# Pacing of the embedding-row gathers on the GpSimd queue: waits on earlier gathers, and the place of the Gram wait

A Trainium2 kernel in raw Bass, reviewed for correctness before it was run.

## The reference

~~~python
import numpy as np
import jax
import jax.numpy as jnp
def _softmax(x, axis=-1):
    return jax.nn.softmax(x, axis=axis)
def _gelu(x):
    return jax.nn.gelu(x, approximate=True)
def _silu(x):
    return jax.nn.silu(x)
def _sigmoid(x):
    return jax.nn.sigmoid(x)
def _layernorm(x, axis=-1, eps=1e-05):
    m = jnp.mean(x, axis=axis, keepdims=True)
    v = jnp.var(x, axis=axis, keepdims=True)
    return (x - m) / jnp.sqrt(v + eps)
def _scatter_add(tgt, idx, src, axis=0):
    return tgt.at[idx].add(src)
def _segment_sum(src, seg, n):
    return jax.ops.segment_sum(src, seg, n)
kernel_name = 'mk_dlrm_tower_d1_rec_r8_2a03e6'
def setup_inputs(seed: int=0):
    np.random.seed(seed)
    _w = jnp.asarray
    def _rec_inputs():
        import jax
        import jax.numpy as jnp
        _tk = jax.random.key(seed)
        ids = jnp.stack([jax.random.randint(jax.random.fold_in(_tk, 200 + f), (2048,), 0, v, jnp.int32) for f, v in enumerate([1000, 1000, 125000, 1000, 12500, 1250, 1000, 12500, 1000, 1000, 1250, 1250, 1000, 1000, 1250, 1000, 1250, 1000, 1000, 1250, 1250, 12500, 1250, 1000, 12500, 1000])], axis=1)
        tbl_0 = 0.05 * jax.random.normal(jax.random.fold_in(_tk, 500 + 0), (1000, 128), jnp.float32)
        tbl_1 = 0.05 * jax.random.normal(jax.random.fold_in(_tk, 500 + 1), (1000, 128), jnp.float32)
        tbl_2 = 0.05 * jax.random.normal(jax.random.fold_in(_tk, 500 + 2), (125000, 128), jnp.float32)
        tbl_3 = 0.05 * jax.random.normal(jax.random.fold_in(_tk, 500 + 3), (1000, 128), jnp.float32)
        tbl_4 = 0.05 * jax.random.normal(jax.random.fold_in(_tk, 500 + 4), (12500, 128), jnp.float32)
        tbl_5 = 0.05 * jax.random.normal(jax.random.fold_in(_tk, 500 + 5), (1250, 128), jnp.float32)
        tbl_6 = 0.05 * jax.random.normal(jax.random.fold_in(_tk, 500 + 6), (1000, 128), jnp.float32)
        tbl_7 = 0.05 * jax.random.normal(jax.random.fold_in(_tk, 500 + 7), (12500, 128), jnp.float32)
        tbl_8 = 0.05 * jax.random.normal(jax.random.fold_in(_tk, 500 + 8), (1000, 128), jnp.float32)
        tbl_9 = 0.05 * jax.random.normal(jax.random.fold_in(_tk, 500 + 9), (1000, 128), jnp.float32)
        tbl_10 = 0.05 * jax.random.normal(jax.random.fold_in(_tk, 500 + 10), (1250, 128), jnp.float32)
        tbl_11 = 0.05 * jax.random.normal(jax.random.fold_in(_tk, 500 + 11), (1250, 128), jnp.float32)
        tbl_12 = 0.05 * jax.random.normal(jax.random.fold_in(_tk, 500 + 12), (1000, 128), jnp.float32)
        tbl_13 = 0.05 * jax.random.normal(jax.random.fold_in(_tk, 500 + 13), (1000, 128), jnp.float32)
        tbl_14 = 0.05 * jax.random.normal(jax.random.fold_in(_tk, 500 + 14), (1250, 128), jnp.float32)
        tbl_15 = 0.05 * jax.random.normal(jax.random.fold_in(_tk, 500 + 15), (1000, 128), jnp.float32)
        tbl_16 = 0.05 * jax.random.normal(jax.random.fold_in(_tk, 500 + 16), (1250, 128), jnp.float32)
        tbl_17 = 0.05 * jax.random.normal(jax.random.fold_in(_tk, 500 + 17), (1000, 128), jnp.float32)
        tbl_18 = 0.05 * jax.random.normal(jax.random.fold_in(_tk, 500 + 18), (1000, 128), jnp.float32)
        tbl_19 = 0.05 * jax.random.normal(jax.random.fold_in(_tk, 500 + 19), (1250, 128), jnp.float32)
        tbl_20 = 0.05 * jax.random.normal(jax.random.fold_in(_tk, 500 + 20), (1250, 128), jnp.float32)
        tbl_21 = 0.05 * jax.random.normal(jax.random.fold_in(_tk, 500 + 21), (12500, 128), jnp.float32)
        tbl_22 = 0.05 * jax.random.normal(jax.random.fold_in(_tk, 500 + 22), (1250, 128), jnp.float32)
        tbl_23 = 0.05 * jax.random.normal(jax.random.fold_in(_tk, 500 + 23), (1000, 128), jnp.float32)
        tbl_24 = 0.05 * jax.random.normal(jax.random.fold_in(_tk, 500 + 24), (12500, 128), jnp.float32)
        tbl_25 = 0.05 * jax.random.normal(jax.random.fold_in(_tk, 500 + 25), (1000, 128), jnp.float32)
        _rk = jax.random.fold_in(_tk, 7)
        r_dense_features = 7.22013e-05 + 1.00017 * jax.random.normal(jax.random.fold_in(_rk, 101), (2048, 128), jnp.float32)
        W_top1 = 0.0456912 * jax.random.normal(jax.random.fold_in(_tk, 801), (479, 512), jnp.float32)
        W_top2 = 0.0441942 * jax.random.normal(jax.random.fold_in(_tk, 802), (512, 256), jnp.float32)
        W_top3 = 0.0625 * jax.random.normal(jax.random.fold_in(_tk, 803), (256, 1), jnp.float32)
        b_top1 = jnp.zeros((512,), jnp.float32)
        b_top2 = jnp.zeros((256,), jnp.float32)
        return (r_dense_features, ids, tbl_0, tbl_1, tbl_2, tbl_3, tbl_4, tbl_5, tbl_6, tbl_7, tbl_8, tbl_9, tbl_10, tbl_11, tbl_12, tbl_13, tbl_14, tbl_15, tbl_16, tbl_17, tbl_18, tbl_19, tbl_20, tbl_21, tbl_22, tbl_23, tbl_24, tbl_25, W_top1, b_top1, W_top2, b_top2, W_top3)
    r_dense_features, ids, tbl_0, tbl_1, tbl_2, tbl_3, tbl_4, tbl_5, tbl_6, tbl_7, tbl_8, tbl_9, tbl_10, tbl_11, tbl_12, tbl_13, tbl_14, tbl_15, tbl_16, tbl_17, tbl_18, tbl_19, tbl_20, tbl_21, tbl_22, tbl_23, tbl_24, tbl_25, W_top1, b_top1, W_top2, b_top2, W_top3 = _rec_inputs()
    def _L0_rec_setup():
        import jax, jax.numpy as jnp
        import numpy as np
        FEATURE_NUM = 27
        key = jax.random.key(seed)
        k1, k2 = jax.random.split(key)
        B, N, D = (8192, FEATURE_NUM - 1, 128)
        dense_features = jax.random.normal(k1, (B, D), dtype=jnp.float32)
        sparse_features = jax.random.normal(k2, (B, N, D), dtype=jnp.float32)
        return {'dense_features': dense_features, 'sparse_features': sparse_features}
    _L0_rec_all = _L0_rec_setup()
    _L0_rec_in = {k: v for k, v in _L0_rec_all.items() if k in ()}
    del _L0_rec_all
    return {'r_dense_features': r_dense_features, 'ids': ids, 'tbl_0': tbl_0, 'tbl_1': tbl_1, 'tbl_2': tbl_2, 'tbl_3': tbl_3, 'tbl_4': tbl_4, 'tbl_5': tbl_5, 'tbl_6': tbl_6, 'tbl_7': tbl_7, 'tbl_8': tbl_8, 'tbl_9': tbl_9, 'tbl_10': tbl_10, 'tbl_11': tbl_11, 'tbl_12': tbl_12, 'tbl_13': tbl_13, 'tbl_14': tbl_14, 'tbl_15': tbl_15, 'tbl_16': tbl_16, 'tbl_17': tbl_17, 'tbl_18': tbl_18, 'tbl_19': tbl_19, 'tbl_20': tbl_20, 'tbl_21': tbl_21, 'tbl_22': tbl_22, 'tbl_23': tbl_23, 'tbl_24': tbl_24, 'tbl_25': tbl_25, 'W_top1': W_top1, 'b_top1': b_top1, 'W_top2': W_top2, 'b_top2': b_top2, 'W_top3': W_top3}
def reference(r_dense_features, ids, tbl_0, tbl_1, tbl_2, tbl_3, tbl_4, tbl_5, tbl_6, tbl_7, tbl_8, tbl_9, tbl_10, tbl_11, tbl_12, tbl_13, tbl_14, tbl_15, tbl_16, tbl_17, tbl_18, tbl_19, tbl_20, tbl_21, tbl_22, tbl_23, tbl_24, tbl_25, W_top1, b_top1, W_top2, b_top2, W_top3):
    import jax
    import jax.numpy as jnp
    def _L0_rec_ref(dense_features, sparse_features):
        import jax, jax.numpy as jnp
        import numpy as np
        FEATURE_NUM = 27
        combined = jnp.concatenate([dense_features[:, None, :], sparse_features], axis=1)
        interactions = jnp.einsum('bfd,bgd->bfg', combined, combined)
        iu, ju = jnp.triu_indices(FEATURE_NUM, k=1)
        return interactions[:, iu, ju]
    e = jnp.stack([tbl_0[ids[:, 0]], tbl_1[ids[:, 1]], tbl_2[ids[:, 2]], tbl_3[ids[:, 3]], tbl_4[ids[:, 4]], tbl_5[ids[:, 5]], tbl_6[ids[:, 6]], tbl_7[ids[:, 7]], tbl_8[ids[:, 8]], tbl_9[ids[:, 9]], tbl_10[ids[:, 10]], tbl_11[ids[:, 11]], tbl_12[ids[:, 12]], tbl_13[ids[:, 13]], tbl_14[ids[:, 14]], tbl_15[ids[:, 15]], tbl_16[ids[:, 16]], tbl_17[ids[:, 17]], tbl_18[ids[:, 18]], tbl_19[ids[:, 19]], tbl_20[ids[:, 20]], tbl_21[ids[:, 21]], tbl_22[ids[:, 22]], tbl_23[ids[:, 23]], tbl_24[ids[:, 24]], tbl_25[ids[:, 25]]], axis=1)
    z = _L0_rec_ref(r_dense_features, e)
    z = z.reshape(z.shape[0], -1)
    h = jnp.concatenate([z, r_dense_features], axis=1)
    h = jnp.maximum(h @ W_top1 + b_top1, 0.0)
    h = jnp.maximum(h @ W_top2 + b_top2, 0.0)
    y = h @ W_top3
    return y
_drawn_inputs = setup_inputs
def setup_inputs(seed=0):
    import zlib
    import numpy as np
    out = dict(_drawn_inputs(seed))
    spreads = {'b_top1': (0.0, 0.1), 'b_top2': (0.0, 0.1)}
    factors = {}
    for name, (base, spread) in spreads.items():
        noise = np.random.default_rng([zlib.crc32(name.encode()), seed]).standard_normal(out[name].shape)
        drawn = base * np.exp(spread * noise) if base else spread * noise
        out[name] = jnp.asarray(drawn.astype(out[name].dtype))
    for name, factor in factors.items():
        out[name] = (out[name] * factor).astype(out[name].dtype)
    return out
~~~

## The kernel before

This version passed the check below.

~~~python
import concourse.bass as bass
from concourse import mybir
from contextlib import ExitStack
NUM_HOT = 13
def dlrm_tower(nc, ids, dense, tables, ident, hot_ids, hot_tables, hot_rows, w1, b1, w2, b2, w3, out):
    fp32 = mybir.dt.float32
    fp32r = mybir.dt.float32r
    i16 = mybir.dt.int16
    i32 = mybir.dt.int32
    ALU = mybir.AluOpType
    ACT = mybir.ActivationFunctionType
    P = 128
    TILES = ids.shape[1]
    TURNS = TILES // 2
    NC = len(tables)
    NH = len(hot_tables)
    NR = NC + 1
    NF = NR + NH
    D = dense.shape[2]
    NJ = NF - 1
    HALF_K = 16
    SB = 2 * P
    HP_ROWS, HC = hot_rows.shape
    SLOTS = 3
    AHEAD = 4
    N1, N2 = w1.shape[1], w2.shape[1]
    C1, C2 = N1 // P, N2 // P
    PIECES, FILL = pair_pieces(NF)
    ZC = len(FILL)
    ZP = max(FILL)
    MOVED = 16 * len(PIECES)
    RELUS = C1 + C2
    GROUPS = [list(range(g, min(g + 4, NR))) for g in range(0, NR, 4)]
    NG = len(GROUPS)
    IDS_A = SLOTS
    HOT = [list(range(f, min(f + 2, NH))) for f in range(0, NH, 2)]
    assert NG == 4 and len(HOT) == 7 and C1 == 4 and C2 == 2
    TILE0 = [("hot", 0), ("hot", 1), ("rows", 0, 0), ("hot", 2), ("rows", 0, 1), ("rows", 0, 2), ("hot", 3),
             ("rows", 0, 3), ("hot", 4), ("hot", 5), ("hot", 6)]
    TILE1 = [("rows", 1, g) for g in range(NG)]
    UNITS = TILE0 + TILE1
    U = len(UNITS)
    BANKS = 3
    assert U % BANKS == 0
    STEPS = (TILE0[:7] + [("round_pairs",)] + TILE0[7:] + [("layer", "1a"), ("gram", 0)] + TILE1[:1]
             + [("layer", "1b")] + TILE1[1:3] + [("dense",)] + TILE1[3:] + [("layer", "2"), ("gram", 1), ("layer", "3")])
    ctx = ExitStack()
    with ctx:
        def sb(name, shape, dt=fp32):
            return ctx.enter_context(nc.sbuf_tensor(name, shape, dt))
        def sem(name):
            return ctx.enter_context(nc.semaphore(name))
        base = nc.sbuf_base
        lows = sb("lows", [P, NH * HC * D + (ZC + 1) * N1])
        hot_raw = lows[:, 0:NH * HC * D].rearrange("p (f c d) -> p f c d", f=NH, c=HC)
        w1_raw = lows[:, NH * HC * D:].rearrange("p (c n) -> p c n", n=N1)
        at = (base + 31) // 32 * 32
        hot_lo = nc.alloc_sbuf_tensor_at("hot_lo", [P, NH, HC, D], fp32r, offset=at)
        w1_lo = nc.alloc_sbuf_tensor_at("w1_lo", [P, ZC + 1, N1], fp32r, offset=at + NH * HC * D * 4)
        idx = sb("idx", [P, TILES, NC], i32)
        rows = sb("rows", [P, NR, D])
        feats = sb("feats", [D, 2, P, NF])
        dense_hi = sb("dense_hi", [D, SB], fp32r)
        dense_lo = sb("dense_lo", [D, SB], fp32r)
        gram = sb("gram", [P, NJ * P])
        pairs = sb("pairs", [P, ZC, SB])
        pairs_lo = pairs[:, :, :].bitcast(fp32r)
        pairs_hi = sb("pairs_hi", [P, ZC, SB], fp32r)
        h1 = sb("h1", [P, C1, SB])
        h2 = h1[:, 0:C2, :]
        ident_sb = sb("ident_sb", [P, P])
        w1_hi = sb("w1_hi", [P, ZC + 1, N1], fp32r)
        w2_sb = sb("w2_sb", [P, C1, N2])
        w3_sb = sb("w3_sb", [P, C2])
        b1_sb = sb("b1_sb", [P, C1])
        b2_sb = sb("b2_sb", [P, C2])
        hot_hi = sb("hot_hi", [P, NH, HC, D], fp32r)
        onehot = [sb(f"onehot{n}", [P, HC, SB], fp32r) for n in range(SLOTS)]
        hot_rows_sb = sb("hot_rows_sb", [P, HC])
        ids_b = sb("ids_b", [P, NH, SB], i16)
        y = gram[64:65, 0:TURNS * SB]
        psum = ctx.enter_context(nc.psum_tensor("psum", [P, 8, 512], fp32))
        FP, ROWS_P, GP, HP = (0, 1, 2), 3, (4, 5), (6, 7)
        LAST = (HP[0], FP[0], HP[1], FP[1])
        idx_in = sem("idx_in")
        dense_in = [sem(f"dense_in{t}") for t in range(2)]
        gathered = [[sem(f"gathered{t}_{g}") for g in range(NG)] for t in range(2)]
        raw_in = [sem(f"raw_in{f}") for f in range(NH)]
        ids_in = [sem(f"ids_in{n}") for n in range(2)]
        hot_rows_in = sem("hot_rows_in")
        ident_in = sem("ident_in")
        weights_in = sem("weights_in")
        raw_w1_in = sem("raw_w1_in")
        w1_rounded = sem("w1_rounded")
        w1_split = sem("w1_split")
        zeroed = sem("zeroed")
        pairs_rounded = sem("pairs_rounded")
        pairs_split = sem("pairs_split")
        dense_rounded = sem("dense_rounded")
        dense_split = sem("dense_split")
        hot_rounded = sem("hot_rounded")
        hot_split = sem("hot_split")
        row_numbers = sem("row_numbers")
        compared = sem("compared")
        hot_done = sem("hot_done")
        rows_done = sem("rows_done")
        feats_out = sem("feats_out")
        gram_done = [sem(f"gram_done{h}") for h in range(2)]
        gram_out = [sem(f"gram_out{h}") for h in range(2)]
        pairs_in = [sem(f"pairs_in{t}") for t in range(2)]
        mlp_a = sem("mlp_a")
        mlp_b = sem("mlp_b")
        relu_out = sem("relu_out")
        y_out = sem("y_out")
        stored = sem("stored")
        block = ctx.enter_context(nc.Block())
        def place(*unit):
            n = UNITS.index(unit)
            return n, FP[n % BANKS]
        def wait_feats(eng, s, *unit):
            eng.wait_ge(feats_out, U * s + place(*unit)[0] + 1)
        def wait_rows(eng, s, t, g):
            eng.wait_ge(rows_done, 2 * NG * s + NG * t + g + 1)
        def wait_rows_free(eng, s, t, g):
            if t == 1:
                wait_rows(eng, s, 0, g)
            elif s > 0:
                wait_rows(eng, s - 1, 1, g)
        def copy_gram(eng, copy, h, s, t, first):
            dst = gram[0:NJ, :].rearrange("i (j q h k) -> i j q h k", j=NJ, q=4, h=2)
            if t == 1:
                eng.wait_ge(pairs_in[0], MOVED * (s + 1))
            elif not first:
                eng.wait_ge(pairs_in[1], MOVED * s)
            eng.wait_ge(gram_done[h], 2 * s + t + 1)
            for q in range(4):
                copy(dst[:, :, q, h, :],
                     psum[32 * q:32 * q + NJ, GP[h], 0:HALF_K * NJ].rearrange(
                         "i (k j) -> i j k", j=NJ)).then_inc(gram_out[h], 1)
        def move_pairs(eng, t, pieces):
            for c, p0, n, j0, w in pieces:
                eng.dma_start(pairs[p0:p0 + n * w, c, t * P:(t + 1) * P],
                              gram[0:n, (j0 - 1) * P:(j0 - 1 + w) * P].rearrange(
                                  "i (j b) -> i j b", j=w)).then_inc(pairs_in[t], 16)
        LAST_HERE = PIECES[0::2]
        LAST_ACT = PIECES[1::2]
        @block.sync
        def _(sp):
            def load_ids(s, part):
                a, b = ((0, IDS_A), (IDS_A, NH))[part]
                if s > 0:
                    sp.wait_ge(compared, NH * (s - 1) + b)
                sp.dma_start(ids_b[:, a:b, :].rearrange("p f b -> p (f b)"),
                             hot_ids[s:s + 1, a * SB:b * SB].to_broadcast([P, (b - a) * SB])).then_inc(
                                 ids_in[part], 16)
            def load_dense(s, t):
                wait_rows_free(sp, s, t, 0)
                sp.dma_start(rows[:, 0, :], dense[2 * s + t, :, :]).then_inc(dense_in[t], 16)
            def wait_gram(s, t):
                if s == 0 and t == 0:
                    sp.wait_ge(zeroed, 1)
                elif t == 0:
                    sp.wait_ge(mlp_b, 2 * s - 1)
                for h in range(2):
                    sp.wait_ge(gram_out[h], 4 * (2 * s + t + 1))
            def load_table(f):
                src = hot_tables[f].rearrange("(p c) d -> p c d", c=HC)
                for a, b in ((0, 112), (112, HP_ROWS)):
                    sp.dma_start(hot_raw[a:b, f, :, :], src[a:b, :, :]).then_inc(raw_in[f], 16)
            sp.dma_start(hot_rows_sb[0:HP_ROWS, :], hot_rows).then_inc(hot_rows_in, 16)
            sp.dma_start(idx[:, :, :], ids).then_inc(idx_in, 16)
            sp.dma_start(ident_sb[:, :], ident).then_inc(ident_in, 16)
            load_ids(0, 0)
            load_table(0)
            load_table(1)
            load_table(2)
            load_dense(0, 0)
            load_table(3)
            load_ids(0, 1)
            for f in range(4, NH):
                load_table(f)
            sp.dma_start(w1_raw, w1.rearrange("(c p) n -> p c n", p=P)).then_inc(raw_w1_in, 16)
            sp.dma_start(w2_sb[:, :, :], w2.rearrange("(c p) n -> p c n", p=P)).then_inc(weights_in, 16)
            sp.dma_start(w3_sb[:, :], w3).then_inc(weights_in, 16)
            sp.dma_start(b1_sb[:, :], b1).then_inc(weights_in, 16)
            sp.dma_start(b2_sb[:, :], b2).then_inc(weights_in, 16)
            for s in range(TURNS):
                load_dense(s, 1)
                if s + 1 < TURNS:
                    load_ids(s + 1, 0)
                wait_gram(s, 0)
                move_pairs(sp, 0, PIECES)
                if s + 1 < TURNS:
                    load_ids(s + 1, 1)
                    load_dense(s + 1, 0)
                wait_gram(s, 1)
                move_pairs(sp, 1, PIECES if s + 1 < TURNS else LAST_HERE)
            sp.wait_ge(y_out, TURNS)
            sp.dma_start(out, y).then_inc(stored, 16)
            sp.wait_ge(stored, 16)
        @block.gpsimd
        def _(pool):
            pool.wait_ge(idx_in, 16)
            for s in range(TURNS):
                for t in range(2):
                    if s > 0 and t == 0:
                        pool.wait_ge(gram_done[1], 2 * s)
                    for g, features in enumerate(GROUPS):
                        wait_rows_free(pool, s, t, g)
                        for f in features:
                            if f > 0:
                                pool.indirect_dma_start(
                                    out=rows[:, f, :], out_offset=None, in_=tables[f - 1],
                                    in_offset=bass.IndirectOffsetOnAxis(ap=idx[:, 2 * s + t, f - 1:f], axis=0),
                                ).then_inc(gathered[t][g], 16)
        @block.vector
        def _(dve):
            def copy(o, x):
                return nc.vector.tensor_copy(o, x)
            def rest(f):
                dve.wait_ge(hot_rounded, f + 1)
                nc.vector.tensor_tensor(hot_lo[0:HP_ROWS, f, :, :].rearrange("p c d -> p (c d)"),
                                        hot_raw[0:HP_ROWS, f, :, :].rearrange("p c d -> p (c d)"),
                                        hot_hi[0:HP_ROWS, f, :, :].rearrange("p c d -> p (c d)").bitcast(fp32),
                                        ALU.subtract).then_inc(hot_split, 1)
            def compare(s, f, first):
                if f == 0 or f == IDS_A:
                    dve.wait_ge(ids_in[f // IDS_A], 16 * (s + 1))
                if f >= SLOTS:
                    dve.wait_ge(hot_done, NH * s + f - SLOTS + 1)
                elif not first:
                    dve.wait_ge(hot_done, NH * (s - 1) + (NH - 1 - (NH - 1 - f) % SLOTS) + 1)
                nc.vector.tensor_tensor(
                    onehot[f % SLOTS][0:HP_ROWS, :, :],
                    ids_b[0:HP_ROWS, f:f + 1, :].to_broadcast([HP_ROWS, HC, SB]),
                    psum[0:HP_ROWS, ROWS_P, 0:HC].rearrange("p (c o) -> p c o", o=1).to_broadcast(
                        [HP_ROWS, HC, SB]),
                    ALU.is_equal).then_inc(compared, 1)
            def rest_of_pairs(s):
                dve.wait_ge(pairs_rounded, s + 1)
                nc.vector.tensor_tensor(pairs_lo[0:ZP, :, :].rearrange("p c b -> p (c b)"),
                                        pairs[0:ZP, :, :].rearrange("p c b -> p (c b)"),
                                        pairs_hi[0:ZP, :, :].rearrange("p c b -> p (c b)").bitcast(fp32),
                                        ALU.subtract).then_inc(pairs_split, 1)
            def rest_of_dense(s):
                dve.wait_ge(dense_rounded, s + 1)
                nc.vector.tensor_tensor(dense_lo[:, :],
                                        feats[:, :, :, 0].rearrange("d t n -> d (t n)"),
                                        dense_hi[:, :].bitcast(fp32),
                                        ALU.subtract).then_inc(dense_split, 1)
            def turn(s, first, last):
                for f in range(SLOTS, NH):
                    compare(s, f, first)
                    if first:
                        rest(f)
                if first:
                    dve.wait_ge(w1_rounded, 1)
                    nc.vector.tensor_tensor(w1_lo[:, :, :].rearrange("p c n -> p (c n)"),
                                            w1_raw.rearrange("p c n -> p (c n)"),
                                            w1_hi[:, :, :].rearrange("p c n -> p (c n)").bitcast(fp32),
                                            ALU.subtract).then_inc(w1_split, 1)
                else:
                    rest_of_pairs(s - 1)
                if not last:
                    compare(s + 1, 0, False)
                copy_gram(dve, copy, 1, s, 0, first)
                if not last:
                    compare(s + 1, 1, False)
                    compare(s + 1, 2, False)
                rest_of_dense(s)
                copy_gram(dve, copy, 1, s, 1, first)
            nc.vector.memset(pairs[:, :, :], 0.0).then_inc(zeroed, 1)
            dve.wait_ge(row_numbers, 1)
            for f in range(SLOTS):
                compare(0, f, True)
                rest(f)
            turn(0, True, False)
            with dve.Fori(1, TURNS - 1) as s:
                turn(s, False, False)
            turn(TURNS - 1, False, True)
            rest_of_pairs(TURNS - 1)
        @block.scalar
        def _(act):
            def copy(o, x):
                return nc.scalar.activation(o, x, ACT.Copy)
            def round_hot(f):
                act.wait_ge(raw_in[f], 32)
                copy(hot_hi[0:HP_ROWS, f, :, :].rearrange("p c d -> p (c d)"),
                     hot_raw[0:HP_ROWS, f, :, :].rearrange("p c d -> p (c d)")).then_inc(hot_rounded, 1)
            def round_w1():
                act.wait_ge(raw_w1_in, 16)
                copy(w1_hi[:, :, :].rearrange("p c n -> p (c n)"),
                     w1_raw.rearrange("p c n -> p (c n)")).then_inc(w1_rounded, 1)
            def round_pairs(s):
                for t in range(2):
                    act.wait_ge(pairs_in[t], MOVED * (s + 1))
                copy(pairs_hi[0:ZP, :, :].rearrange("p c b -> p (c b)"),
                     pairs[0:ZP, :, :].rearrange("p c b -> p (c b)")).then_inc(pairs_rounded, 1)
            def copy_hot(s, u):
                n, bank = place("hot", u)
                a, w = HOT[u][0], len(HOT[u])
                act.wait_ge(hot_done, NH * s + a + w)
                copy(feats[:, :, :, NR + a:NR + a + w].rearrange("d t n f -> d (t n) f"),
                     psum[:, bank, 0:w * SB].rearrange("d (f n) -> d n f", f=w)).then_inc(feats_out, 1)
            def copy_rows(s, t, g, first):
                n, bank = place("rows", t, g)
                w = len(GROUPS[g])
                wait_rows(act, s, t, g)
                if g == 0 and not first:
                    act.wait_ge(dense_split, s)
                copy(feats[:, t, :, 4 * g:4 * g + w],
                     psum[:, bank, 0:w * P].rearrange("d (f n) -> d n f", f=w)).then_inc(feats_out, 1)
            def round_dense(s):
                for t in range(2):
                    wait_feats(act, s, "rows", t, 0)
                copy(dense_hi[:, :], feats[:, :, :, 0].rearrange("d t n -> d (t n)")).then_inc(dense_rounded, 1)
            def relu(dst, bias, bank, chunks):
                for n, c in enumerate(chunks):
                    nc.scalar.activation(dst[:, c, :], psum[:, bank, n * SB:(n + 1) * SB], ACT.Relu,
                                         bias=bias[:, c:c + 1]).then_inc(relu_out, 1)
            def last_layer1(s):
                for c in range(C1):
                    act.wait_ge((mlp_a, mlp_b)[c // 2], 2 * s + 1)
                    nc.scalar.activation(h1[:, c, :], psum[:, LAST[c], 0:SB], ACT.Relu,
                                         bias=b1_sb[:, c:c + 1]).then_inc(relu_out, 1)
            def layer1a(s):
                act.wait_ge(mlp_a, 2 * s + 1)
                relu(h1, b1_sb, HP[0], (0, 1))
            def layer1b(s):
                act.wait_ge(mlp_b, 2 * s + 1)
                relu(h1, b1_sb, HP[1], (2, 3))
            def layer2(s):
                act.wait_ge(mlp_a, 2 * s + 2)
                relu(h2, b2_sb, HP[0], (0, 1))
            def layer3(s):
                act.wait_ge(mlp_b, 2 * s + 2)
                copy(y[:, bass.ds(s * SB, SB)], psum[0:1, HP[1], 0:SB]).then_inc(y_out, 1)
            layers = {"1a": layer1a, "1b": layer1b, "2": layer2, "3": layer3}
            def turn(s, first):
                for kind, *n in STEPS:
                    if kind == "hot":
                        copy_hot(s, *n)
                        if first:
                            for f in (2 * n[0] + AHEAD, 2 * n[0] + AHEAD + 1):
                                if f < NH:
                                    round_hot(f)
                            if n[0] == len(HOT) - 1:
                                round_w1()
                    elif kind == "rows":
                        copy_rows(s, *n, first)
                    elif kind == "gram":
                        copy_gram(act, copy, 0, s, *n, first)
                    elif kind == "dense":
                        round_dense(s)
                    elif kind == "round_pairs" and not first:
                        round_pairs(s - 1)
                    elif kind == "layer" and not first:
                        layers[n[0]](s - 1)
            act.wait_ge(hot_rows_in, 16)
            copy(psum[0:HP_ROWS, ROWS_P, 0:HC], hot_rows_sb[0:HP_ROWS, :]).then_inc(row_numbers, 1)
            for f in range(AHEAD):
                round_hot(f)
            turn(0, True)
            act.wait_ge(weights_in, 16 * 4)
            with act.Fori(1, TURNS) as s:
                turn(s, False)
            for h in range(2):
                act.wait_ge(gram_out[h], 8 * TURNS)
            move_pairs(act, 1, LAST_ACT)
            round_pairs(TURNS - 1)
            last_layer1(TURNS - 1)
            layer2(TURNS - 1)
            layer3(TURNS - 1)
        @block.tensor
        def _(pe):
            def wait_bank(s, n):
                if not (isinstance(s, int) and U * s + n < BANKS):
                    pe.wait_ge(feats_out, U * s + n - BANKS + 1)
            def hot(s, u, first):
                n, bank = place("hot", u)
                wait_bank(s, n)
                for f in HOT[u]:
                    pe.wait_ge(compared, NH * s + f + 1)
                    for part in (hot_hi, hot_lo):
                        if first:
                            pe.wait_ge(hot_rounded if part is hot_hi else hot_split, f + 1)
                        for c in range(HC):
                            mm = nc.tensor.matmul(psum[:, bank, (f % 2) * SB:(f % 2 + 1) * SB],
                                                  part[0:HP_ROWS, f, c, :],
                                                  onehot[f % SLOTS][0:HP_ROWS, c, :],
                                                  start=(part is hot_hi and c == 0),
                                                  stop=(part is hot_lo and c == HC - 1))
                    mm.then_inc(hot_done, 1)
            def transposes(s, t, g):
                n, bank = place("rows", t, g)
                if g == 0:
                    pe.wait_ge(dense_in[t], 16 * (s + 1))
                pe.wait_ge(gathered[t][g], 16 * sum(f > 0 for f in GROUPS[g]) * (s + 1))
                wait_bank(s, n)
                for m, f in enumerate(GROUPS[g]):
                    mm = nc.tensor.transpose(psum[:, bank, m * P:(m + 1) * P], rows[:, f, :], ident_sb[:, :])
                mm.then_inc(rows_done, 1)
            def grams(s, t, first):
                wait_feats(pe, s, *(TILE0, TILE1)[t][-1])
                for h in range(2):
                    if not (first and t == 0):
                        pe.wait_ge(gram_out[h], 4 * (2 * s + t))
                    for k in range(HALF_K):
                        for q in range(4):
                            n = 32 * q + HALF_K * h + k
                            mm = nc.tensor.matmul(psum[32 * q:32 * q + NJ, GP[h], k * NJ:(k + 1) * NJ],
                                                  feats[:, t, n, 0:NJ], feats[:, t, n, 1:NF],
                                                  start=True, stop=True)
                    mm.then_inc(gram_done[h], 1)
            def layer1_piece(o, c, n):
                z = (n - 1) % (ZC + 1)
                if n == 0:
                    rows_in, x_hi, x_lo = D, dense_hi[:, :], dense_lo[:, :]
                else:
                    rows_in, x_hi, x_lo = FILL[z], pairs_hi[0:FILL[z], z, :], pairs_lo[0:FILL[z], z, :]
                w_hi, w_lo = (w[0:rows_in, z, c * P:(c + 1) * P] for w in (w1_hi, w1_lo))
                nc.tensor.matmul(o, w_hi, x_hi, start=(n == 0), stop=False)
                nc.tensor.matmul(o, w_hi, x_lo, start=False, stop=False)
                return nc.tensor.matmul(o, w_lo, x_hi, start=False, stop=(n == ZC))
            def layer1(half, done):
                for c in (2 * half, 2 * half + 1):
                    for n in range(ZC + 1):
                        mm = layer1_piece(psum[:, HP[half], (c % 2) * SB:(c % 2 + 1) * SB], c, n)
                mm.then_inc(done, 1)
            def last_layer1(s):
                pe.wait_ge(dense_split, s + 1)
                pe.wait_ge(relu_out, RELUS * s)
                pe.wait_ge(y_out, s)
                pe.wait_ge(feats_out, U * (s + 1))
                for c in range(C1):
                    layer1_piece(psum[:, LAST[c], 0:SB], c, 0)
                pe.wait_ge(pairs_split, s + 1)
                for c in range(C1):
                    for n in range(1, ZC + 1):
                        mm = layer1_piece(psum[:, LAST[c], 0:SB], c, n)
                    if c % 2 == 1:
                        mm.then_inc((mlp_a, mlp_b)[c // 2], 1)
            def layer1a(s):
                pe.wait_ge(pairs_split, s + 1)
                pe.wait_ge(dense_split, s + 1)
                pe.wait_ge(w1_split, 1)
                if not (isinstance(s, int) and s == 0):
                    pe.wait_ge(relu_out, RELUS * s)
                layer1(0, mlp_a)
            def layer1b(s):
                if not (isinstance(s, int) and s == 0):
                    pe.wait_ge(y_out, s)
                layer1(1, mlp_b)
            def layer2(s):
                pe.wait_ge(relu_out, RELUS * s + 2)
                for m in range(C2):
                    for c in range(C1):
                        if m == 0 and c > 1:
                            pe.wait_ge(relu_out, RELUS * s + c + 1)
                        mm = nc.tensor.matmul(psum[:, HP[0], m * SB:(m + 1) * SB],
                                              w2_sb[:, c, m * P:(m + 1) * P], h1[:, c, :],
                                              start=(c == 0), stop=(c == C1 - 1))
                mm.then_inc(mlp_a, 1)
            def layer3(s):
                pe.wait_ge(relu_out, RELUS * (s + 1))
                for m in range(C2):
                    mm = nc.tensor.matmul(psum[0:1, HP[1], 0:SB], w3_sb[:, m:m + 1], h2[:, m, :],
                                          start=(m == 0), stop=(m == C2 - 1))
                mm.then_inc(mlp_b, 1)
            layers = {"1a": layer1a, "1b": layer1b, "2": layer2, "3": layer3}
            def turn(s, first):
                for kind, *n in STEPS:
                    if kind == "hot":
                        hot(s, *n, first)
                    elif kind == "rows":
                        transposes(s, *n)
                    elif kind == "gram":
                        grams(s, *n, first)
                    elif kind == "layer" and not first:
                        layers[n[0]](s - 1)
            pe.wait_ge(ident_in, 16)
            turn(0, True)
            pe.wait_ge(weights_in, 16 * 4)
            with pe.Fori(1, TURNS) as s:
                turn(s, False)
            last_layer1(TURNS - 1)
            layer2(TURNS - 1)
            layer3(TURNS - 1)
def pair_pieces(nf):
    blocks, top = [], nf - 1
    while top > 0:
        w = min(3, top)
        blocks.append((top, top - w + 1, w))
        top -= w
    size = [n * w for n, _, w in blocks]
    def place(fill, at):
        if at == len(blocks):
            return []
        for c in range(len(fill)):
            if fill[c] + size[at] <= 128:
                rest = place(fill[:c] + [fill[c] + size[at]] + fill[c + 1:], at + 1)
                if rest is not None:
                    return [c] + rest
        return None
    chunks = -(-sum(size) // 128)
    while (placed := place([0] * chunks, 0)) is None:
        chunks += 1
    fill, pieces = [0] * chunks, []
    for c, (n, j0, w) in zip(placed, blocks):
        pieces.append((c, fill[c], n, j0, w))
        fill[c] += n * w
    return pieces, fill
def kernel(**inputs):
    import numpy as np
    import concourse.bacc as bacc
    from concourse.bass_utils import run_bass_kernel_spmd
    ids = np.asarray(inputs["ids"])
    dense = np.asarray(inputs["r_dense_features"])
    w1 = np.asarray(inputs["W_top1"])
    tables = [np.asarray(inputs[f"tbl_{f}"]) for f in range(ids.shape[1])]
    batch, d = dense.shape
    nf = len(tables) + 1
    hot = [f for f, x in enumerate(tables) if x.shape[0] == 1000][:NUM_HOT]
    cold = [f for f in range(len(tables)) if f not in hot]
    order = [0] + [f + 1 for f in cold + hot]
    def by_tile(a):
        return a.reshape(batch // 128, 128, -1)
    pieces, fill = pair_pieces(nf)
    rows = np.full((len(fill) + 1, 128), -1)
    row_of = {(i, j): n for n, (i, j) in enumerate(zip(*np.triu_indices(nf, 1)))}
    for c, p0, n, j0, w in pieces:
        for i in range(n):
            for j in range(j0, j0 + w):
                if i < j:
                    rows[c, p0 + w * i + j - j0] = row_of[tuple(sorted((order[i], order[j])))]
    rows[-1, :d] = len(row_of) + np.arange(d)
    padded = np.concatenate([w1, np.zeros((1, w1.shape[1]), w1.dtype)])
    arrays = {
        "ids": by_tile(ids)[:, :, cold].transpose(1, 0, 2),
        "dense": by_tile(dense),
        "ident": np.eye(128, dtype=np.float32),
        "hot_ids": np.ascontiguousarray(ids[:, hot].T).view(np.int16)[:, 0::2].reshape(
            len(hot), batch // 256, 256).transpose(1, 0, 2).reshape(batch // 256, -1),
        "hot_rows": np.arange(1000, dtype=np.float32).reshape(125, 8),
        "w1": padded[rows.ravel()],
        "b1": np.asarray(inputs["b_top1"]).reshape(-1, 128).T,
        "w2": np.asarray(inputs["W_top2"]),
        "b2": np.asarray(inputs["b_top2"]).reshape(-1, 128).T,
        "w3": np.asarray(inputs["W_top3"]).reshape(-1, 128).T,
    }
    for f, x in enumerate(tables):
        arrays[f"table{f}"] = x
    arrays = {k: np.ascontiguousarray(v) for k, v in arrays.items()}
    nc = bacc.Bacc("TRN2", target_bir_lowering=False, num_devices=1, dynamic_dma_scratch_size=8192)
    ap = {k: nc.dram_tensor(k, v.shape, mybir.dt.from_np(v.dtype), kind="ExternalInput").ap()
          for k, v in arrays.items()}
    out = nc.dram_tensor("out", (1, batch), mybir.dt.float32, kind="ExternalOutput").ap()
    dlrm_tower(nc, ap["ids"], ap["dense"], [ap[f"table{f}"] for f in cold], ap["ident"], ap["hot_ids"],
               [ap[f"table{f}"] for f in hot], ap["hot_rows"],
               ap["w1"], ap["b1"], ap["w2"], ap["b2"], ap["w3"], out)
    r = run_bass_kernel_spmd(nc, [arrays], core_ids=[0])
    return r.results[0]["out"].reshape(batch, 1)
~~~

## The change

The change paces the indirect gathers that GpSimd issues, so that only a short tail of earlier gathers is still in flight when the next group is queued. From turn 1 on, each group except group 0 of t = 1 first waits until all but one of the previous group's gathers have landed. The wait on `gram_done[1]` moves from before group 0 to before group 1, so a new turn's first gathers can start while the previous turn's Gram products finish. Buffers and arithmetic stay as they were.

~~~diff
--- before.py
+++ after.py
@@ -199,15 +199,22 @@
             sp.dma_start(out, y).then_inc(stored, 16)
             sp.wait_ge(stored, 16)
         @block.gpsimd
         def _(pool):
+            def wait_landed(s, t, g):
+                if g > 0:
+                    pool.wait_ge(gathered[t][g - 1], 16 * (sum(f > 0 for f in GROUPS[g - 1]) * (s + 1) - 1))
+                elif t == 0:
+                    pool.wait_ge(gathered[1][NG - 1], 16 * (len(GROUPS[NG - 1]) * s - 1))
             pool.wait_ge(idx_in, 16)
             for s in range(TURNS):
                 for t in range(2):
-                    if s > 0 and t == 0:
-                        pool.wait_ge(gram_done[1], 2 * s)
                     for g, features in enumerate(GROUPS):
                         wait_rows_free(pool, s, t, g)
+                        if s > 0:
+                            wait_landed(s, t, g)
+                        if s > 0 and t == 0 and g == 1:
+                            pool.wait_ge(gram_done[1], 2 * s)
                         for f in features:
                             if f > 0:
                                 pool.indirect_dma_start(
                                     out=rows[:, f, :], out_offset=None, in_=tables[f - 1],
~~~

## The check

The check is the build for the chip, then a run in the instruction-level simulator with its race detector on. The run must end, and the outputs must be finite and agree with the reference within bounds. The ways it can end:

A. it passes
B. a data race: two accesses to the same memory (SBUF, PSUM or DRAM) that nothing orders, a PSUM bank conflict among them
C. a semaphore race: a wait that different increments can meet, or an increment or clear that is not ordered with a wait and can change what the wait sees
D. deadlock or hang: instructions wait on each other for ever, whether the build finds the cycle, the simulator stops, or the run times out
E. NaN or inf turns up in an output or on the way
F. wrong values: finite, but they differ from the reference by more than the check allows
G. a read of memory that was never written or still holds another tile's data, or an access out of bounds
H. the build refuses the kernel: no space, an operand or instruction that the hardware rules do not allow, or a check of the builder such as low-precision accumulation
I. the chip stops the program with an error

## The review, before the run

Only the GpSimd stream changes, so the questions are what orders its writes to `rows`, whether its new waits can be met, and what those waits mean.

**Counts.** With 13 hot tables, `NC` = 13 and `NR` = 14. `GROUPS` is [0..3], [4..7], [8..11], [12,13], holding 3, 4, 4 and 2 gathers. `TURNS` = 8 and the Python loop is unrolled, so every `s` is an int.
- For g > 0 the threshold is `16 * (n * (s + 1) - 1)`. At s = 1 that is 80 for group 0 (total 96) and 112 for groups 1 and 2 (total 128).
- For g = 0, t = 0 the wait is on `gathered[1][3]` at `16 * (2 * s - 1)`, which is 16 at s = 1 (total 32).
- For g = 0, t = 1 there is no new wait.

Every threshold lies below what Pool has already issued, so no wait needs a gather issued after it.

**Deadlock.** `gram_done[1] >= 2 * s` needs both Grams of turn s-1. They depend on gathers, copies and pair moves of turn s-1 and earlier, and on nothing in Pool's turn s. Moving the wait behind group 0 closes no cycle.

**Data in `rows`.** The old Gram wait did not protect this buffer. Group (s,0,g) is guarded by `wait_rows(eng, s - 1, 1, g)` and group (s,1,g) by `wait_rows(eng, s, 0, g)`. Both still precede the gathers, and `rows_done` comes from PE's last transpose of the group. PE still reads only after the full count `16 * sum(f > 0 ...) * (s + 1)`. `idx` is loaded once and awaited. An early group 0 therefore overwrites only transposed rows.

**Reuse of `gathered`.** The next turn's increments on one semaphore come after `rows_done`, hence after PE's full wait. They also follow Pool's own wait in program order. Turns do not mix.

**Shapes, PSUM, numerics.** These are unchanged. The output path, the Gram banks and the hi/lo splits keep their waits. The descriptor backlog is not obviously larger, since the new waits limit it from turn 1 on.

**Least trusted: the partial DMA counts in `wait_landed`.** Take s = 1, t = 0, g = 2. `gathered[0][1]` stands at 64 from turn 0, and four gathers are in flight, each adding 16. Pool waits for 112, so any three of the four can meet the wait and the fourth may land before or after it.

The Trainium skill page "DMA: Bandwidth & Descriptors" says a transfer's increments come separately from 16 engines and that completion has no queue order. So 112 can even be a mixture in which no chosen three gathers have wholly landed. At g = 0 the wait for 16 over two in-flight gathers can be met by either one.

No data depends on which gather met the wait, because it only paces the queue. The values should therefore be right. A detector that asks which increments satisfy a wait has still no unique answer, and no other semaphore orders the gathers of one group.

The rest of the kernel avoids this pattern. `raw_in`, `ids_in`, `dense_in` and `gathered` are split into separate semaphores. `weights_in` is awaited only at `16 * 4`, `pairs_in` only at multiples of `MOVED`, and `raw_in` only at 32. Intermediate values are awaited only on semaphores that one compute engine increments in order, such as `feats_out` and `relu_out`. `wait_landed` is the first place that waits for part of a batch of concurrent DMAs.

It passes only if the detector treats gathers of one software queue as completing in order. That is possible, since all of them are issued by Pool, but no line of the kernel provides that order.

Chances: A 0.29, B 0.02, C 0.64, D 0.02, E 0.005, F 0.005, G 0.005, H 0.01, I 0.005.

Forecast: C

## The result

The version failed with a semaphore race.

~~~text
SemaphoreRace: Pool (I-420) waits for semaphore $110 gathered1_3 >= 16, which can be met by Pool (I-413) (incremented it to 16) and also by Pool (I-416) (incremented it to 32): on hardware the wait may pass after either.
~~~

## The repair

A later version passed the same check. Against the failing version:

~~~diff
--- before.py
+++ after.py
@@ -85,6 +85,7 @@
         idx_in = sem("idx_in")
         dense_in = [sem(f"dense_in{t}") for t in range(2)]
         gathered = [[sem(f"gathered{t}_{g}") for g in range(NG)] for t in range(2)]
+        gathered_last = [[sem(f"gathered_last{t}_{g}") for g in range(NG)] for t in range(2)]
         raw_in = [sem(f"raw_in{f}") for f in range(NH)]
         ids_in = [sem(f"ids_in{n}") for n in range(2)]
         hot_rows_in = sem("hot_rows_in")
@@ -126,6 +127,8 @@
                 wait_rows(eng, s, 0, g)
             elif s > 0:
                 wait_rows(eng, s - 1, 1, g)
+        def wait_gathered(eng, s, t, g):
+            eng.wait_ge(gathered[t][g], 16 * (sum(f > 0 for f in GROUPS[g]) - 1) * (s + 1))
         def copy_gram(eng, copy, h, s, t, first):
             dst = gram[0:NJ, :].rearrange("i (j q h k) -> i j q h k", j=NJ, q=4, h=2)
             if t == 1:
@@ -202,9 +205,9 @@
         def _(pool):
             def wait_landed(s, t, g):
                 if g > 0:
-                    pool.wait_ge(gathered[t][g - 1], 16 * (sum(f > 0 for f in GROUPS[g - 1]) * (s + 1) - 1))
+                    wait_gathered(pool, s, t, g - 1)
                 elif t == 0:
-                    pool.wait_ge(gathered[1][NG - 1], 16 * (len(GROUPS[NG - 1]) * s - 1))
+                    wait_gathered(pool, s - 1, 1, NG - 1)
             pool.wait_ge(idx_in, 16)
             for s in range(TURNS):
                 for t in range(2):
@@ -219,7 +222,7 @@
                                 pool.indirect_dma_start(
                                     out=rows[:, f, :], out_offset=None, in_=tables[f - 1],
                                     in_offset=bass.IndirectOffsetOnAxis(ap=idx[:, 2 * s + t, f - 1:f], axis=0),
-                                ).then_inc(gathered[t][g], 16)
+                                ).then_inc((gathered_last if f == features[-1] else gathered)[t][g], 16)
         @block.vector
         def _(dve):
             def copy(o, x):
@@ -402,7 +405,8 @@
                 n, bank = place("rows", t, g)
                 if g == 0:
                     pe.wait_ge(dense_in[t], 16 * (s + 1))
-                pe.wait_ge(gathered[t][g], 16 * sum(f > 0 for f in GROUPS[g]) * (s + 1))
+                wait_gathered(pe, s, t, g)
+                pe.wait_ge(gathered_last[t][g], 16 * (s + 1))
                 wait_bank(s, n)
                 for m, f in enumerate(GROUPS[g]):
                     mm = nc.tensor.transpose(psum[:, bank, m * P:(m + 1) * P], rows[:, f, :], ident_sb[:, :])
~~~

## Which parts matter

Each of these was run through the same check:

- only the part of the repair at lines 88 to 88 (from `raw_in = [sem(f"raw_in{f}") for f in range(NH)]`) of the failing version: failed with a semaphore race, as before
- only the part of the repair at lines 129 to 129 (from `def copy_gram(eng, copy, h, s, t, first):`) of the failing version: failed with a semaphore race, as before
- the repair without its part at lines 205 to 207 (from `pool.wait_ge(gathered[t][g - 1], 16 * (sum(f > 0 for f in GROUPS[g - 1`) of the failing version: deadlocked ("DeadlockException: Deadlock detected! / simulate(): machine quiescent with 7 timeline(s) still parked — deadlock: /   core 0 I-1191: parked on SemWait { wait: SyncWait { sync_type: semaphore, id: 149, ant_name: Some("hot_done"), wait_mode: sem_ge_reg, wait_value: None, wait_reg: Some("DVE_tmp_1188") }, receive_overhead_ns: 7 }")
- the repair without its part at lines 222 to 222 (from `).then_inc(gathered[t][g], 16)`) of the failing version: failed with a semaphore race ("SemaphoreRace: PE (I-1604) waits for semaphore $103 gathered0_0 >= 32, which can be met by Pool (I-337) (incremented it to 16), Pool (I-340) (incremented it to 32) and also by Pool (I-340) (incremented it to 32), Pool (I-343) (incremented it to 48): on hardware the wait may pass after either.")
- the repair without its part at lines 405 to 405 (from `pe.wait_ge(gathered[t][g], 16 * sum(f > 0 for f in GROUPS[g]) * (s + 1`) of the failing version: deadlocked ("DeadlockException: Deadlock detected! / simulate(): machine quiescent with 37 timeline(s) still parked — deadlock: /   core 0 I-1107: parked on SemWait { wait: SyncWait { sync_type: semaphore, id: 149, ant_name: Some("hot_done"), wait_mode: sem_ge_imm, wait_value: Some(5), wait_reg: None }, receive_overhead_ns: 7 }")

## Why

**The fault.** The failing `wait_landed` waits for part of a batch of concurrent DMAs that share one semaphore. `pool.wait_ge(gathered[1][NG - 1], 16 * (len(GROUPS[NG - 1]) * s - 1))` and the matching line for `g > 0` ask for all but one of a group's increments. Every gather of a group adds 16 to the same `gathered[t][g]`. The value says how many completions arrived and not which gathers they came from.

**The arithmetic of the message.** `GROUPS[3]` is [12, 13], so `gathered[1][3]` receives two increments of 16 per turn. The threshold is `16 * (2 * s - 1)`, which equals 16 only at s = 1. That wait, at s = 1, t = 0, g = 0, is also the first new wait on Pool's path. Pool has then issued both gathers of turn 0 on this semaphore (I-413 and I-416 in the message).

Nothing orders those two gathers against each other or both before the wait. The `wait_rows_free` just ahead asks for `rows_done >= 5`, the transposes of t = 1, g = 0. On `rows_done`, only a wait for 8 would imply that group 3 had been awaited by PE. So either gather may be the one that brings the value to 16, and the detector reports this.

**The repair.** Each group's last gather now increments `gathered_last[t][g]`, and the others increment `gathered[t][g]`. `wait_gathered` asks for `16 * (n - 1) * (s + 1)`, which is every increment issued so far on that semaphore. No subset can meet it. PE additionally waits for `gathered_last[t][g]` at `16 * (s + 1)`, so it still has the whole group before transposing.

This cures the ambiguity: the wait now means that every gather but the last has landed.

**What the partial runs decide.** Declaring the semaphores alone, or adding `wait_gathered` alone, leaves the race as before. They only supply names. The other three parts must go together.
- Without the increment split, the reported race moves to PE. Its wait `gathered0_0 >= 32` can be met by two of the three gathers, and the message names two such pairs. In that variant nothing increments `gathered_last`, so PE's second wait could never be met; that is read from the code.
- Without PE's new waits, the run deadlocks. PE does `("hot", 0)` and `("hot", 1)`, which bring `hot_done` to 4, and then reaches `("rows", 0, 0)`. There it wants 48 on `gathered[0][0]`, which gets only 32. DVE's `compare` for f = 7 wants `hot_done >= 5`, the printed wait value. PE's missing increment comes after its blocked transposes.
- Without the new Pool waits, the run also deadlocks. By count, Pool at s = 1, t = 0, g = 0 passes and issues its gathers. At g = 1 it wants 80 on `gathered[0][0]`, which has 4 increments, or 64. Nothing issued later can come, so PE starves and DVE waits on `hot_done`. The message prints only the `hot_done` waiter, so Pool's place is a count and not something the tool names.

**What has nothing to do with it.** The move of `pool.wait_ge(gram_done[1], 2 * s)` to g = 1 stays in the passing version.

**Not settled.** The tool stopped at the first race, so whether it would also object to each `g > 0` wait was not shown separately, though the same arithmetic applies. Waiting for the full group count on the old semaphore should also remove the race (not run), at the price of keeping none of the awaited group's gathers in flight.

## On a chip

The ambiguity is real on a chip: the Trainium skill page "DMA: Bandwidth & Descriptors" says a DMA's 16 is counted by engines that finish independently, and that two DMAs in flight on one semaphore can fill each other's count. By the code it would do no harm to values here, because PE still waits for each group's full count and the reuse of `rows` is guarded by `rows_done`; only the pace of Pool's issue would vary. No chip run is shown.

## The review in hindsight

The forecast was right. The deciding step was to take `wait_landed` as a wait on part of a batch and put numbers on it: "At g = 0 the wait for 16 over two in-flight gathers can be met by either one." That is the instruction and value in the tool's message.

Setting this apart from the data question also held up. The review showed that PE's full wait and `rows_done` protect `rows`, and then saw that the detector asks about the wait's meaning rather than its use.

One step was asserted rather than counted: "no other semaphore orders the gathers of one group." The `wait_rows_free` call just before the wait could have closed the race. It asks for `rows_done >= 5` at s = 1, t = 0, g = 0, while group 3 of t = 1 is transposed only at 8. That count would have ruled out one way to a pass. The 0.29 left for a pass rested on another, the detector treating one queue's gathers as completing in order, which the count does not decide.

## What to carry to other kernels

When a change adds a wait on a semaphore that several DMAs in flight increment, compare the threshold with everything that can have been issued on it before the wait passes. A threshold that needs some but not all of the increments still in flight can be met by different subsets, even when all the DMAs come from one queue and no data depends on the answer. To wait for all but the last, give the last DMA its own semaphore, then change every increment and every wait on the old one together, with a wait on both semaphores for each reader of the whole batch; the partial runs here raced or deadlocked when one was left behind.
